# A change to a kernel

A Trainium2 kernel in Tile for eight cores. Each change is traced through the code before it is run; then its result is given, and at the end why.

## The inputs

From the reference program:

~~~python
kernel_name = 'mk_xattn_seq_d1_seqx_r8_48d724'
~~~

The reference program's inputs, by name, type and shape, before any split over the cores:

~~~text
x: bfloat16 [8, 256, 128]
ctx_768: bfloat16 [8, 1601, 96]
L0_xattn_wq1: bfloat16 [128, 1024]
L0_xattn_wk1: bfloat16 [128, 1024]
L0_xattn_wv1: bfloat16 [128, 1024]
L0_xattn_wo1: bfloat16 [1024, 128]
L0_xattn_bo1: bfloat16 [128]
L0_xattn_g1: bfloat16 [128]
L0_xattn_b1: bfloat16 [128]
L0_xattn_wq2: bfloat16 [128, 1024]
L0_xattn_wk2: bfloat16 [96, 1024]
L0_xattn_wv2: bfloat16 [96, 1024]
L0_xattn_wo2: bfloat16 [1024, 128]
L0_xattn_bo2: bfloat16 [128]
L0_xattn_g2: bfloat16 [128]
L0_xattn_b2: bfloat16 [128]
L0_xattn_w_ff1: bfloat16 [128, 1024]
L0_xattn_b_ff1: bfloat16 [1024]
L0_xattn_w_ff2: bfloat16 [512, 128]
L0_xattn_b_ff2: bfloat16 [128]
L0_xattn_g3: bfloat16 [128]
L0_xattn_b3: bfloat16 [128]
~~~

## The kernel

This version passes the check below.

~~~python
from concourse import bass, mybir
BF = mybir.dt.bfloat16
F32 = mybir.dt.float32
I32 = mybir.dt.int32
ACTF = mybir.ActivationFunctionType
OP = mybir.AluOpType
AX = mybir.AxisListType
ET = mybir.EngineType
ALL = ("core_a", "core_b", "hbm")
def input_shard_spec():
    return {"x": (ALL, None, None), "ctx_768": (ALL, None, None)}
def kernel(tc, ins, outs):
    nc = tc.nc
    out = outs[0]
    W = {k[len("L0_xattn_"):]: v for k, v in ins.items() if k.startswith("L0_xattn_")}
    x_d = ins["x"][0, :, :]
    c_d = ins["ctx_768"][0, :, :]
    with (
        tc.sbuf_pool(name="const", bufs=1) as cp,
        tc.sbuf_pool(name="work", bufs=3) as wp,
    ):
        def ct(shape, dt, name):
            return cp.tile(shape, dt, name=name)
        x_sb = ct([128, 2, 128], BF, "x_sb")
        vt1 = ct([2, 128], BF, "vt1")
        vt = ct([128, 128], BF, "vt")
        ident = ct([128, 128], BF, "ident")
        zw = ct([128, 512], BF, "zw")
        wq1 = ct([128, 1024], BF, "wq1")
        wk1 = ct([128, 1024], BF, "wk1")
        wv1 = ct([128, 1024], BF, "wv1")
        wv2 = ct([96, 1024], BF, "wv2")
        wo1 = ct([128, 8, 128], BF, "wo1")
        wo2 = ct([128, 8, 128], BF, "wo2")
        wf1 = ct([128, 1024], BF, "wf1")
        wf2 = ct([128, 4, 128], BF, "wf2")
        cst = ct([128, 13, 96], BF, "cst")
        ones = ct([128, 1], F32, "ones")
        neg_half = ct([128, 2], F32, "neg_half")
        vcol1 = ct([128, 2], F32, "vcol1")
        vcol = ct([128, 15], F32, "vcol")
        rall = ct([128, 2, 2, 16], F32, "rall")
        hT = ct([128, 256], BF, "hT")
        qT1 = ct([128, 2, 8, 128], BF, "qT1")
        kT1 = ct([128, 8, 256], BF, "kT1")
        v1 = ct([128, 2, 16, 65], BF, "v1")
        condT = ct([96, 13, 124], BF, "condT")
        wqT = ct([128, 8, 128], BF, "wqT")
        wkT = ct([128, 8, 96], BF, "wkT")
        A = ct([128, 16, 96], BF, "A")
        V2 = ct([128, 13, 16, 65], BF, "V2")
        x1 = ct([128, 2, 128], F32, "x1")
        x2 = ct([128, 2, 128], F32, "x2")
        h2T = ct([128, 2, 128], BF, "h2T")
        h3T = ct([128, 2, 128], BF, "h3T")
        QT = ct([96, 2, 16, 128], BF, "QT")
        oT = ct([128, 2, 8, 128], BF, "oT")
        y = ct([128, 2, 128], BF, "y")
        every = ct([128, 8, 256], BF, "every")
        on_s = [ct([128, 1024], BF, f"on_s{t}") for t in range(2)]
        on_x = [ct([128, 1024], BF, f"on_x{t}") for t in range(2)]
        gg0 = ct([128, 512], F32, "gg0")
        as0 = ct([128, 512], F32, "as0")
        ge0 = ct([128, 512], F32, "ge0")
        ge1 = ct([128, 512], F32, "ge1")
        Av = A[:].rearrange("p (a b) c -> p a b c", b=2)
        nc.sync.dma_start(out=x_sb[:], in_=x_d.rearrange("(p t) d -> p t d", t=2))
        h0, h1 = slice(0, 512), slice(512, 1024)
        nc.sync.dma_start(out=wq1[:, h0], in_=W["wq1"][:, h0])
        nc.sync.dma_start(out=wk1[:, h0], in_=W["wk1"][:, h0])
        nc.sync.dma_start(out=vt1[0:1, :], in_=W["g1"][:].unsqueeze(0))
        nc.sync.dma_start(out=vt1[1:2, :], in_=W["b1"][:].unsqueeze(0))
        nc.sync.dma_start(out=cst[0:123, :, :], in_=c_d[0:1599, :].rearrange("(p c) d -> p c d", c=13))
        nc.sync.dma_start(out=cst[123:124, 0:2, :], in_=c_d[1599:1601, :].unsqueeze(0))
        nc.sync.dma_start(out=wq1[:, h1], in_=W["wq1"][:, h1])
        nc.sync.dma_start(out=wk1[:, h1], in_=W["wk1"][:, h1])
        nc.sync.dma_start(out=wv1[:], in_=W["wv1"][:, :])
        nc.sync.dma_start_transpose(out=wkT[:], in_=W["wk2"][:, :])
        nc.sync.dma_start_transpose(out=wqT[:], in_=W["wq2"][:, :])
        nc.sync.dma_start(out=wo1[:], in_=W["wo1"][:, :].rearrange("(c p) d -> p c d", p=128))
        nc.sync.dma_start(out=wv2[:], in_=W["wv2"][:, :])
        nc.sync.dma_start(out=wo2[:], in_=W["wo2"][:, :].rearrange("(c p) d -> p c d", p=128))
        nc.sync.dma_start(out=wf1[:], in_=W["w_ff1"][:, :])
        nc.sync.dma_start(out=wf2[:], in_=W["w_ff2"][:, :].rearrange("(c p) d -> p c d", p=128))
        nc.vector.memset(zw[:], 0.0)
        nc.gpsimd.memset(neg_half[:], -0.5)
        nc.gpsimd.memset(ident[:], 0.0)
        nc.gpsimd.affine_select(out=ident[:], in_=ident[:], compare_op=OP.not_equal, fill=1.0,
                                base=0, pattern=[[-1, 128]], channel_multiplier=1)
        nc.vector.memset(vt[:], 0.0)
        nc.gpsimd.memset(condT[:, 2:13, 123:124], 0.0)
        nc.gpsimd.memset(v1[:, :, :, 64:65], 1.0)
        nc.gpsimd.memset(ones[:], 1.0)
        def sel(r):
            return ident[:, r:r + 1].to_broadcast([128, 128])
        P = {}
        def tile_of(tag, shape, dt, name):
            return P[tag].tile(list(shape), dt, name=name, tag=tag)
        def acc(name, shape=(128, 512), dt=F32):
            return tile_of("acc", shape, dt, name)
        def misc(name, shape=(128, 512), dt=F32):
            return tile_of("misc", shape, dt, name)
        def sct(name, shape=(128, 2, 512), dt=F32):
            return tile_of("sc", shape, dt, name)
        def ccopy(eng, o, i):
            if eng == "a":
                nc.scalar.copy(o, i)
            else:
                nc.vector.tensor_copy(o, i)
        def ln_stats(src, mv):
            st = wp.tile([128, 6], F32, name="bnst")
            nc.vector.bn_stats(out=st[:], in_=src)
            nc.vector.bn_aggr(out=mv, in_=st[:])
        def ln_rstd(var, rs, n):
            ve = wp.tile([128, 2], F32, name="ve")
            nc.vector.tensor_scalar(out=ve[:, 0:n], in0=var, scalar1=1e-5, scalar2=None, op0=OP.add)
            nc.gpsimd.tensor_tensor(out=rs, in0=ve[:, 0:n], in1=neg_half[:, 0:n], op=OP.pow)
        def ln_norm(src, mean, rs):
            nrm = wp.tile([128, 128], BF, name="nrm")
            nc.vector.tensor_scalar(out=nrm[:], in0=src, scalar1=mean, scalar2=rs, op0=OP.subtract, op1=OP.mult)
            return nrm
        def ln_T(nrm, vc, hT_out, ptile, eng="v"):
            pt = ptile("pt", (128, 128), BF)
            nc.tensor.transpose(pt[:], nrm[:], ident[:])
            if eng == "a":
                nc.scalar.activation(hT_out, pt[:], ACTF.Identity, bias=vc[:, 1:2], scale=vc[:, 0:1])
                return
            nc.vector.tensor_scalar(out=hT_out, in0=pt[:], scalar1=vc[:, 0:1], scalar2=vc[:, 1:2],
                                    op0=OP.mult, op1=OP.add)
        def ln_a(src):
            mv = wp.tile([128, 2], F32, name="mv")
            rs = wp.tile([128, 1], F32, name="rs")
            ln_stats(src, mv[:])
            ln_rstd(mv[:, 1:2], rs[:], 1)
            return src, mv, rs
        def ln_b(st, vc, hT_out, ptile):
            src, mv, rs = st
            nrm = ln_norm(src, mv[:, 0:1], rs[:])
            ln_T(nrm, vc, hT_out, ptile)
        def cond_T(c0, n, eng, ptile):
            pc = ptile("pc", (96, 1024), BF)
            for i in range(n):
                rows = 124 if c0 + i < 2 else 123
                nc.tensor.transpose(pc[:, i * 124:i * 124 + rows], cst[0:rows, c0 + i, :], ident[0:rows, 0:rows])
            pcv = pc[:, 0:n * 124].rearrange("p (a b) -> p a b", b=124)
            if c0 < 2:
                ccopy(eng, condT[:, c0:2, :], pcv[:, 0:2 - c0, :])
            c1 = max(c0, 2)
            ccopy(eng, condT[:, c1:c0 + n, 0:123], pcv[:, c1 - c0:n, 0:123])
        v2_done = set()
        def v2_chunk(j, c, eng, ptile):
            pb = ptile("pv2")
            nc.tensor.matmul(pb[0:124, :], lhsT=condT[:, c, :], rhs=wv2[:, j * 512:(j + 1) * 512], start=True, stop=True)
            ccopy(eng, V2[0:124, c, 8 * j:8 * j + 8, 0:64], pb[0:124, :].rearrange("p (h d) -> p h d", d=64))
            v2_done.add((j, c))
        def a_build(p0, par, eng, ptile):
            pa = ptile("pa")
            for i in range(4):
                nc.tensor.matmul(pa[:, i * 96:(i + 1) * 96], lhsT=wqT[par * 64:(par + 1) * 64, p0 + i, :],
                                 rhs=wkT[par * 64:(par + 1) * 64, p0 + i, :], start=True, stop=True)
            ccopy(eng, Av[:, p0:p0 + 4, par, :], pa[:, 0:384].rearrange("p (a c) -> p a c", c=96))
        def k_proj(g, eng, ptile):
            pq = ptile("pk")
            for i in range(2):
                nc.tensor.matmul(pq[:, i * 256:(i + 1) * 256], lhsT=wk1[:, (2 * g + i) * 128:(2 * g + i + 1) * 128], rhs=hT[:], start=True, stop=True)
            ccopy(eng, kT1[:, 2 * g:2 * g + 2, :].rearrange("p a b -> p (a b)"), pq[:])
        def q_proj(t, j, eng, ptile):
            pq = ptile("pq")
            for i in range(4):
                nc.tensor.matmul(pq[:, i * 128:(i + 1) * 128], lhsT=wq1[:, (4 * j + i) * 128:(4 * j + i + 1) * 128],
                                 rhs=hT[:, t * 128:(t + 1) * 128], start=True, stop=True)
            ccopy(eng, qT1[:, t, 4 * j:4 * j + 4, :].rearrange("p a b -> p (a b)"), pq[:])
        def v1_proj(c, j, eng, ptile):
            pb = ptile("pv1")
            nc.tensor.matmul(pb[:], lhsT=hT[:, c * 128:(c + 1) * 128], rhs=wv1[:, j * 512:(j + 1) * 512], start=True, stop=True)
            ccopy(eng, v1[:, c, 8 * j:8 * j + 8, 0:64], pb[:].rearrange("p (h d) -> p h d", d=64))
        def self_scores(t, g, neg=None, warm=0):
            sc = sct("sc1")
            for _ in range(warm):
                nc.tensor.matmul(sc[:, 0, :], lhsT=zw[:, 0:128], rhs=zw[:], start=True, stop=True)
            scv = sc[:].rearrange("p b (c a q) -> p b c a q", c=2, a=2)
            for c in range(2):
                for i in range(2):
                    p = 2 * g + i
                    for par in range(2):
                        sl = slice(par * 64, par * 64 + 64)
                        nc.tensor.matmul(scv[:, par, c, i, :], lhsT=kT1[sl, p, c * 128:(c + 1) * 128],
                                         rhs=qT1[sl, t, p, :], start=True, stop=neg is None)
                        if neg is not None:
                            h = 2 * p + par
                            nc.tensor.matmul(scv[:, par, c, i, :], lhsT=neg["sel"][:, h:h + 1].to_broadcast([128, 128]),
                                             rhs=neg["mT"][:], start=False, stop=True)
            e1 = wp.tile([128, 2, 2, 2, 128], BF, name="e1", bufs=8)
            nc.scalar.activation(e1[:].rearrange("p a b c d -> p (a b c d)"), sc[:].rearrange("p a b -> p (a b)"), ACTF.Exp, scale=0.125)
            return e1
        def norm_out(ac, rr, on, g):
            acv = ac[:, 0:260].rearrange("p (h d) -> p h d", d=65)
            nc.vector.reciprocal(rr, acv[:, :, 64])
            nc.vector.tensor_tensor(out=on[:, g * 256:(g + 1) * 256].rearrange("p (h d) -> p h d", d=64), in0=acv[:, :, 0:64],
                                    in1=rr.unsqueeze(2).to_broadcast([128, 4, 64]), op=OP.mult)
        def self_pv(t, g, e1, on, ptile):
            ac = ptile("ac1")
            first = True
            for c in range(2):
                for i in range(2):
                    for par in range(2):
                        hh = 2 * i + par
                        nc.tensor.matmul(ac[:, hh * 65:(hh + 1) * 65], lhsT=e1[:, par, c, i, :], rhs=v1[:, c, 4 * g + hh, :],
                                         start=first, stop=(c == 1), skip_group_check=True)
                        first = False
            norm_out(ac, rall[:, 0, t, 4 * g:4 * g + 4], on, g)
        def o_T(on, t, i0, n, eng, ptile):
            po = ptile("po", (128, 1024), BF)
            for i in range(n):
                nc.tensor.transpose(po[:, i * 128:(i + 1) * 128], on[:, (i0 + i) * 128:(i0 + i + 1) * 128], ident[:])
            ccopy(eng, oT[:, t, i0:i0 + n, :].rearrange("p a b -> p (a b)"), po[:, 0:n * 128])
        def o_proj(ps, wo, t, i0, n, brow=None, xres=None):
            if brow is not None:
                nc.tensor.matmul(ps, lhsT=sel(brow), rhs=vt[:], start=True, stop=False)
            if xres is not None:
                nc.tensor.matmul(ps, lhsT=ident[:], rhs=xres, start=False, stop=False)
            for i in range(i0, i0 + n):
                nc.tensor.matmul(ps, lhsT=oT[:, t, i, :], rhs=wo[:, i, :], start=False, stop=(i == 7))
        def q2_proj(t, g, eng, ptile):
            pq = ptile("pq2")
            for i in range(4):
                nc.tensor.matmul(pq[0:96, i * 128:(i + 1) * 128], lhsT=A[:, 4 * g + i, :], rhs=h2T[:, t, :], start=True, stop=True)
            ccopy(eng, QT[:, t, 4 * g:4 * g + 4, :].rearrange("p a b -> p (a b)"), pq[0:96, :])
        def dummies(sc, n):
            for _ in range(n):
                nc.tensor.matmul(sc[:, 1, :], lhsT=zw[:, 0:128], rhs=zw[:], start=True, stop=True)
        def x_scores(items, neg=None, sc=None):
            if sc is None:
                sc = sct("sc2")
            for i, (t, g, c) in enumerate(items):
                nc.tensor.matmul(sc[0:124, i, :], lhsT=condT[:, c, :], rhs=QT[:, t, 4 * g:4 * g + 4, :],
                                 start=True, stop=neg is None, skip_group_check=neg is not None)
                if neg is not None:
                    for hh in range(4):
                        h = 4 * g + hh
                        nc.tensor.matmul(sc[0:124, i, hh * 128:(hh + 1) * 128], lhsT=neg["sel"][:, h:h + 1].to_broadcast([128, 124]),
                                         rhs=neg["mT"][:], start=False, stop=True, skip_group_check=True)
            return sc
        def x_exp(sc, items):
            n = len(items)
            e2 = wp.tile([128, 2, 4, 128], BF, name="e2", bufs=16)
            nc.scalar.activation(e2[0:124, 0:n].rearrange("p a b c -> p (a b c)"), sc[0:124, 0:n, :].rearrange("p a b -> p (a b)"), ACTF.Exp, scale=0.125)
            return e2
        acs = {}
        def x_pv(e2, i, item, on):
            t, g, c = item
            if c == 0:
                acs[t, g] = acc("ac2")
            ac = acs[t, g]
            kk = 124 if c < 2 else 123
            for hh in range(4):
                nc.tensor.matmul(ac[:, hh * 65:(hh + 1) * 65], lhsT=e2[0:kk, i, hh, :], rhs=V2[0:kk, c, 4 * g + hh, :],
                                 start=(c == 0 and hh == 0), stop=(c == 12), skip_group_check=True)
            if c == 12:
                norm_out(ac, rall[:, 1, t, 4 * g:4 * g + 4], on, g)
        def ff1_bias(k, ps):
            for i in range(4):
                nc.tensor.matmul(ps[:, i * 128:(i + 1) * 128], lhsT=vt[:], rhs=sel(4 + 4 * k + i),
                                 start=(i == 0), stop=False, skip_group_check=True)
        def ff1_main(t, k, ps):
            for i in range(4):
                f = 4 * k + i
                nc.tensor.matmul(ps[:, i * 128:(i + 1) * 128], lhsT=wf1[:, f * 128:(f + 1) * 128], rhs=h3T[:, t, :],
                                 start=False, stop=True, skip_group_check=True)
        def ff2(t, a_src, ge, po):
            u = wp.tile([128, 4, 128], BF, name="u")
            nc.tensor.matmul(po, lhsT=sel(14), rhs=vt[:], start=True, stop=False)
            for hf in range(2):
                fs = slice(256 * hf, 256 * hf + 256)
                nc.vector.tensor_tensor(out=u[:, 2 * hf:2 * hf + 2, :].rearrange("p a b -> p (a b)"), in0=a_src[:, fs], in1=ge[:, fs], op=OP.mult)
                for i in range(2 * hf, 2 * hf + 2):
                    nc.tensor.matmul(po, lhsT=u[:, i, :], rhs=wf2[:, i, :], start=False, stop=(i == 3))
            nc.vector.tensor_tensor(out=y[:, t, :], in0=po, in1=x2[:, t, :], op=OP.add)
        with (
            tc.manual_schedule(engines={ET.PE, ET.Activation, ET.DVE, ET.Pool}),
            tc.psum_pool(name="sc", bufs=2) as P["sc"],
            tc.psum_pool(name="acc", bufs=2) as P["acc"],
            tc.psum_pool(name="misc", bufs=2) as P["misc"],
        ):
            wt = sct("warm")
            for i in range(8):
                nc.tensor.matmul(wt[:, 0, :], lhsT=zw[:, 0:128], rhs=zw[:], start=True, stop=True)
            mv1 = ct([128, 2, 2], F32, "mv1")
            rs1 = ct([128, 2], F32, "rs1")
            for t in range(2):
                ln_stats(x_sb[:, t, :], mv1[:, t, :])
            ln_rstd(mv1[:, :, 1], rs1[:], 2)
            nrm1 = [ln_norm(x_sb[:, t, :], mv1[:, t, 0:1], rs1[:, t:t + 1]) for t in range(2)]
            nc.gpsimd.memset(V2[:, :, :, 64:65], 1.0)
            for i, n in enumerate(["g2", "b2", "bo1"]):
                r = {"g2": 0, "b2": 1, "bo1": 12}[n]
                nc.gpsimd.dma_start(out=vt[r:r + 1, :], in_=W[n][:].unsqueeze(0))
            nc.gpsimd.dma_start(out=vt[4:12, :], in_=W["b_ff1"][:].rearrange("(a b) -> a b", b=128))
            for r, n in ((2, "g3"), (3, "b3"), (13, "bo2"), (14, "b_ff2")):
                nc.gpsimd.dma_start(out=vt[r:r + 1, :], in_=W[n][:].unsqueeze(0))
            pv = misc("pv", (128, 128), BF)
            nc.tensor.transpose(pv[:, 0:2], vt1[:], ident[0:2, 0:2])
            nc.vector.tensor_copy(vcol1[:], pv[:, 0:2])
            ln_T(nrm1[0], vcol1, hT[:, 0:128], misc)
            ln_T(nrm1[1], vcol1, hT[:, 128:256], misc, "a")
            v2q = [(j, c) for j in range(2) for c in range(13)]
            def v2(eng, ptile=misc, n=1):
                for _ in range(n):
                    if v2q:
                        v2_chunk(*v2q.pop(0), eng, ptile)
            e = {}
            q_proj(0, 0, "a", acc)
            k_proj(0, "v", acc)
            q_proj(0, 1, "a", misc)
            k_proj(1, "v", misc)
            e[0, 0] = self_scores(0, 0)
            v1_proj(1, 1, "a", acc)
            k_proj(2, "v", acc)
            e[0, 1] = self_scores(0, 1)
            k_proj(3, "v", misc)
            v1_proj(0, 0, "v", misc)
            e[0, 2] = self_scores(0, 2)
            v1_proj(1, 0, "v", acc)
            v1_proj(0, 1, "v", acc)
            e[0, 3] = self_scores(0, 3)
            self_pv(0, 0, e[0, 0], on_s[0], misc)
            self_pv(0, 1, e[0, 1], on_s[0], misc)
            q_proj(1, 0, "a", acc)
            self_pv(0, 2, e[0, 2], on_s[0], acc)
            o_T(on_s[0], 0, 0, 4, "v", misc)
            e[1, 0] = self_scores(1, 0)
            self_pv(0, 3, e[0, 3], on_s[0], misc)
            ps1 = acc("ps1")
            o_proj(ps1[:, 0:128], wo1, 0, 0, 4, 12, x_sb[:, 0, :])
            o_T(on_s[0], 0, 4, 4, "v", misc)
            o_proj(ps1[:, 0:128], wo1, 0, 4, 4)
            st = ln_a(ps1[:, 0:128])
            e[1, 1] = self_scores(1, 1)
            a_build(0, 0, "v", misc)
            pvc = misc("pvc", (128, 128), BF)
            nc.tensor.transpose(pvc[:, 0:15], vt[0:15, :], ident[0:15, 0:15])
            nc.vector.tensor_copy(vcol[:], pvc[:, 0:15])
            q_proj(1, 1, "a", acc)
            a_build(0, 1, "a", misc)
            src, mv, rs = st
            nrm = ln_norm(src, mv[:, 0:1], rs[:])
            cond_T(0, 8, "v", misc)
            e[1, 2] = self_scores(1, 2)
            ln_T(nrm, vcol[:, 0:2], h2T[:, 0, :], acc)
            cond_T(8, 5, "a", misc)
            q2_proj(0, 0, "a", misc)
            a_build(4, 0, "v", misc)
            self_pv(1, 0, e[1, 0], on_s[1], acc)
            nc.vector.tensor_copy(x1[:, 0, :], ps1[:, 0:128])
            e[1, 3] = self_scores(1, 3)
            items = [(t, g, c) for t in range(2) for g in range(4) for c in range(13)]
            steps = [items[0:1]] + [items[i:i + 2] for i in range(1, 103, 2)] + [items[103:104]]
            scs = {}
            scs[0] = x_scores(steps[0])
            scs[1] = x_scores(steps[1])
            def a_oproj(t, wo, brow, xres, fin):
                ps = misc("psp")
                o_proj(ps[:, 0:128], wo, t, 0, 8, brow, xres)
                fin(ps[:, 0:128])
            def fin1(ps):
                nc.vector.tensor_copy(x1[:, 1, :], ps)
            def fin2(ps):
                nc.vector.tensor_tensor(out=x2[:, 0, :], in0=ps, in1=x1[:, 0, :], op=OP.add)
            lnst = {}
            def lna(key, src):
                lnst[key] = ln_a(src)
            def lnn(key):
                src, mv, rs = lnst[key]
                lnst[key] = ln_norm(src, mv[:, 0:1], rs[:])
            def lnt(key, vc, o):
                ln_T(lnst[key], vc, o, misc)
            def a_ff1(k, dst):
                ps = misc("pf")
                ff1_bias(k, ps)
                ff1_main(0, k, ps)
                nc.vector.tensor_copy(dst[:], ps[:])
            def L(f, *a):
                return lambda: f(*a)
            closed = {}
            def after(t, g):
                return lambda s: closed.get((t, g), 99) < s
            chains = [
                [(s, None, L(v2, "va"[s % 3 == 1])) for s in range(26)],
                [(0, None, L(a_build, 4, 1, "v", misc)), (1, None, L(q2_proj, 0, 1, "v", misc)),
                 (5, None, L(q2_proj, 0, 2, "v", misc)), (7, None, L(q2_proj, 0, 3, "v", misc))],
                [(2 * g, None, L(self_pv, 1, g, e[1, g], on_s[1], misc)) for g in range(1, 4)] + [
                    (9, None, L(o_T, on_s[1], 1, 0, 8, "v", misc)),
                    (11, None, L(a_oproj, 1, wo1, 12, x_sb[:, 1, :], fin1)),
                    (12, None, L(lna, "b2", x1[:, 1, :])),
                    (13, None, L(lnn, "b2")),
                    (15, None, L(lnt, "b2", vcol[:, 0:2], h2T[:, 1, :])),
                ] + [(16 + 2 * g, None, L(q2_proj, 1, g, "v", misc)) for g in range(4)],
                [(27, after(0, 3), L(o_T, on_x[0], 0, 0, 8, "v", misc)),
                 (29, None, L(a_oproj, 0, wo2, 13, None, fin2)),
                 (30, None, L(lna, "a3", x2[:, 0, :])),
                 (31, None, L(lnn, "a3")),
                 (33, None, L(lnt, "a3", vcol[:, 2:4], h3T[:, 0, :])),
                 (34, None, L(a_ff1, 1, gg0)),
                 (36, None, L(a_ff1, 0, as0))],
                [(33 + 7 * g, after(1, g), L(o_T, on_x[1], 1, 2 * g, 2, "v", misc)) for g in range(3)],
            ]
            pend = []
            v2_old = set(v2_done)
            nst = len(steps)
            for s in range(nst):
                e2 = x_exp(scs.pop(s), steps[s])
                if s + 2 < nst:
                    scs[s + 2] = x_scores(steps[s + 2])
                for i, it in enumerate(steps[s]):
                    pend.append((e2, i, it))
                n = 0
                while pend and n < 4 and (pend[0][2][1] // 2, pend[0][2][2]) in v2_old:
                    a = pend.pop(0)
                    x_pv(*a, on_x[a[2][0]])
                    if a[2][2] == 12:
                        closed[a[2][0], a[2][1]] = s
                    n += 1
                v2_old = set(v2_done)
                for ch in chains:
                    if ch and ch[0][0] <= s and (ch[0][1] is None or ch[0][1](s)):
                        ch.pop(0)[2]()
            assert not pend and not v2q and not any(chains)
            big_a = sct("tail_a")
            big_b = sct("tail_b")
            po = big_a[:, 0, 0:128]
            o_proj(po, wo2, 1, 0, 6, 13)
            ff1_bias(1, big_b[:, 0, :])
            ff1_bias(0, big_b[:, 1, :])
            nc.scalar.activation(ge0[:], gg0[:], ACTF.Gelu)
            o_T(on_x[1], 1, 6, 2, "v", misc)
            o_proj(po, wo2, 1, 6, 2)
            nc.vector.tensor_tensor(out=x2[:, 1, :], in0=po, in1=x1[:, 1, :], op=OP.add)
            st = ln_a(x2[:, 1, :])
            ln_b(st, vcol[:, 2:4], h3T[:, 1, :], acc)
            ff1_main(1, 1, big_b[:, 0, :])
            ff1_main(1, 0, big_b[:, 1, :])
            for hf in range(2):
                fs = slice(256 * hf, 256 * hf + 256)
                nc.scalar.activation(ge1[:, fs], big_b[:, 0, fs], ACTF.Gelu)
            pff = misc("pff")
            ff2(0, as0[:], ge0[:], pff[:, 0:128])
            pff = misc("pff")
            ff2(1, big_b[:, 1, :], ge1[:], pff[:, 0:128])
            yf = y[:].rearrange("p a b -> p (a b)")
            with tc.collective(replica_groups=[list(range(8))], shared_outs=[every[:]], sems=1) as cc:
                (recv,) = cc.sems
                cc.remote_dma_broadcast_einops(every[:], yf, remote_sem=recv, repeat="R p f -> S p R f")
                cc.wait_inc(recv, 16, acquire=[every[:]])
        nc.sync.dma_start(out=out[:, :, :].rearrange("r (p t) d -> p r (t d)", t=2), in_=every[:])
~~~

## The check

Each version is built for the chip and then run in the instruction-level simulator with its race detector on. The run must end, and the outputs must be finite and agree with the reference within bounds. A version can fail by a data race, a semaphore race, a deadlock, NaN or inf, wrong values, a read of memory that it has not written, or a refusal by the build. The simulator fills memory that was never written with NaN and refuses most reads of bytes that still belong to an earlier tile. Tile gives a tile its slot at its first write; tiles of one tag take their slots in the order in which the code first writes them, while other ready work may be reordered; a deadlock over slots is found when the kernel is built. The race detector takes semaphore waits and drains, with what follows from them, as order. Queue order serves between TensorE's matmuls and transposes, except in the row-tile case below; on another engine it does not order a compute instruction's write after an earlier compute instruction's read, whatever the distance. It also counts as data races, when nothing orders them, two engines on one PSUM bank and 32-partition quadrant, reads included; two matmuls from different row tiles of one tiling mode into one bank and quadrant; and two Pool instructions in which different Q7 cores both read or both write the same 16 partitions, the cores being counted from each operand's start partition. A wait on an engine's compute instruction covers its earlier compute instructions. Most reads of SBUF or PSUM bytes last written under another tensor's name are refused, padding included.

## Change 1, to the kernel above

~~~diff
--- before.py
+++ after.py
@@ -23,7 +23,8 @@
             return cp.tile(shape, dt, name=name)
         x_sb = ct([128, 2, 128], BF, "x_sb")
         vt1 = ct([2, 128], BF, "vt1")
-        vt = ct([128, 128], BF, "vt")
+        vta = ct([3, 128], BF, "vta")
+        vtb = ct([12, 128], BF, "vtb")
         ident = ct([128, 128], BF, "ident")
         zw = ct([128, 512], BF, "zw")
         wq1 = ct([128, 1024], BF, "wq1")
@@ -38,7 +39,8 @@
         ones = ct([128, 1], F32, "ones")
         neg_half = ct([128, 2], F32, "neg_half")
         vcol1 = ct([128, 2], F32, "vcol1")
-        vcol = ct([128, 15], F32, "vcol")
+        vcol2 = ct([128, 2], F32, "vcol2")
+        vcol3 = ct([128, 2], F32, "vcol3")
         rall = ct([128, 2, 2, 16], F32, "rall")
         hT = ct([128, 256], BF, "hT")
         qT1 = ct([128, 2, 8, 128], BF, "qT1")
@@ -70,11 +72,11 @@
         nc.sync.dma_start(out=wk1[:, h0], in_=W["wk1"][:, h0])
         nc.sync.dma_start(out=vt1[0:1, :], in_=W["g1"][:].unsqueeze(0))
         nc.sync.dma_start(out=vt1[1:2, :], in_=W["b1"][:].unsqueeze(0))
-        nc.sync.dma_start(out=cst[0:123, :, :], in_=c_d[0:1599, :].rearrange("(p c) d -> p c d", c=13))
-        nc.sync.dma_start(out=cst[123:124, 0:2, :], in_=c_d[1599:1601, :].unsqueeze(0))
         nc.sync.dma_start(out=wq1[:, h1], in_=W["wq1"][:, h1])
         nc.sync.dma_start(out=wk1[:, h1], in_=W["wk1"][:, h1])
         nc.sync.dma_start(out=wv1[:], in_=W["wv1"][:, :])
+        nc.sync.dma_start(out=cst[0:123, :, :], in_=c_d[0:1599, :].rearrange("(p c) d -> p c d", c=13))
+        nc.sync.dma_start(out=cst[123:124, 0:2, :], in_=c_d[1599:1601, :].unsqueeze(0))
         nc.sync.dma_start_transpose(out=wkT[:], in_=W["wk2"][:, :])
         nc.sync.dma_start_transpose(out=wqT[:], in_=W["wq2"][:, :])
         nc.sync.dma_start(out=wo1[:], in_=W["wo1"][:, :].rearrange("(c p) d -> p c d", p=128))
@@ -87,12 +89,11 @@
         nc.gpsimd.memset(ident[:], 0.0)
         nc.gpsimd.affine_select(out=ident[:], in_=ident[:], compare_op=OP.not_equal, fill=1.0,
                                 base=0, pattern=[[-1, 128]], channel_multiplier=1)
-        nc.vector.memset(vt[:], 0.0)
         nc.gpsimd.memset(condT[:, 2:13, 123:124], 0.0)
         nc.gpsimd.memset(v1[:, :, :, 64:65], 1.0)
         nc.gpsimd.memset(ones[:], 1.0)
-        def sel(r):
-            return ident[:, r:r + 1].to_broadcast([128, 128])
+        def sel(rows, r):
+            return ident[0:rows, r:r + 1].to_broadcast([rows, 128])
         P = {}
         def tile_of(tag, shape, dt, name):
             return P[tag].tile(list(shape), dt, name=name, tag=tag)
@@ -148,11 +149,20 @@
             c1 = max(c0, 2)
             ccopy(eng, condT[:, c1:c0 + n, 0:123], pcv[:, c1 - c0:n, 0:123])
         v2_done = set()
+        deferred = []
         def v2_chunk(j, c, eng, ptile):
             pb = ptile("pv2")
             nc.tensor.matmul(pb[0:124, :], lhsT=condT[:, c, :], rhs=wv2[:, j * 512:(j + 1) * 512], start=True, stop=True)
-            ccopy(eng, V2[0:124, c, 8 * j:8 * j + 8, 0:64], pb[0:124, :].rearrange("p (h d) -> p h d", d=64))
-            v2_done.add((j, c))
+            def evac():
+                ccopy(eng, V2[0:124, c, 8 * j:8 * j + 8, 0:64], pb[0:124, :].rearrange("p (h d) -> p h d", d=64))
+                v2_done.add((j, c))
+            if eng == "a":
+                deferred.append(evac)
+            else:
+                evac()
+        def flush():
+            while deferred:
+                deferred.pop(0)()
         def a_build(p0, par, eng, ptile):
             pa = ptile("pa")
             for i in range(4):
@@ -174,10 +184,10 @@
             pb = ptile("pv1")
             nc.tensor.matmul(pb[:], lhsT=hT[:, c * 128:(c + 1) * 128], rhs=wv1[:, j * 512:(j + 1) * 512], start=True, stop=True)
             ccopy(eng, v1[:, c, 8 * j:8 * j + 8, 0:64], pb[:].rearrange("p (h d) -> p h d", d=64))
-        def self_scores(t, g, neg=None, warm=0):
+        def self_scores(t, g, neg=None):
+            return self_exp(self_mm(t, g, neg))
+        def self_mm(t, g, neg=None):
             sc = sct("sc1")
-            for _ in range(warm):
-                nc.tensor.matmul(sc[:, 0, :], lhsT=zw[:, 0:128], rhs=zw[:], start=True, stop=True)
             scv = sc[:].rearrange("p b (c a q) -> p b c a q", c=2, a=2)
             for c in range(2):
                 for i in range(2):
@@ -190,6 +200,8 @@
                             h = 2 * p + par
                             nc.tensor.matmul(scv[:, par, c, i, :], lhsT=neg["sel"][:, h:h + 1].to_broadcast([128, 128]),
                                              rhs=neg["mT"][:], start=False, stop=True)
+            return sc
+        def self_exp(sc):
             e1 = wp.tile([128, 2, 2, 2, 128], BF, name="e1", bufs=8)
             nc.scalar.activation(e1[:].rearrange("p a b c d -> p (a b c d)"), sc[:].rearrange("p a b -> p (a b)"), ACTF.Exp, scale=0.125)
             return e1
@@ -216,7 +228,7 @@
             ccopy(eng, oT[:, t, i0:i0 + n, :].rearrange("p a b -> p (a b)"), po[:, 0:n * 128])
         def o_proj(ps, wo, t, i0, n, brow=None, xres=None):
             if brow is not None:
-                nc.tensor.matmul(ps, lhsT=sel(brow), rhs=vt[:], start=True, stop=False)
+                nc.tensor.matmul(ps, lhsT=sel(*brow[1:]), rhs=brow[0][:], start=True, stop=False)
             if xres is not None:
                 nc.tensor.matmul(ps, lhsT=ident[:], rhs=xres, start=False, stop=False)
             for i in range(i0, i0 + n):
@@ -260,7 +272,7 @@
                 norm_out(ac, rall[:, 1, t, 4 * g:4 * g + 4], on, g)
         def ff1_bias(k, ps):
             for i in range(4):
-                nc.tensor.matmul(ps[:, i * 128:(i + 1) * 128], lhsT=vt[:], rhs=sel(4 + 4 * k + i),
+                nc.tensor.matmul(ps[:, i * 128:(i + 1) * 128], lhsT=vtb[:], rhs=sel(12, 2 + 4 * k + i),
                                  start=(i == 0), stop=False, skip_group_check=True)
         def ff1_main(t, k, ps):
             for i in range(4):
@@ -269,7 +281,7 @@
                                  start=False, stop=True, skip_group_check=True)
         def ff2(t, a_src, ge, po):
             u = wp.tile([128, 4, 128], BF, name="u")
-            nc.tensor.matmul(po, lhsT=sel(14), rhs=vt[:], start=True, stop=False)
+            nc.tensor.matmul(po, lhsT=sel(12, 11), rhs=vtb[:], start=True, stop=False)
             for hf in range(2):
                 fs = slice(256 * hf, 256 * hf + 256)
                 nc.vector.tensor_tensor(out=u[:, 2 * hf:2 * hf + 2, :].rearrange("p a b -> p (a b)"), in0=a_src[:, fs], in1=ge[:, fs], op=OP.mult)
@@ -292,12 +304,11 @@
             ln_rstd(mv1[:, :, 1], rs1[:], 2)
             nrm1 = [ln_norm(x_sb[:, t, :], mv1[:, t, 0:1], rs1[:, t:t + 1]) for t in range(2)]
             nc.gpsimd.memset(V2[:, :, :, 64:65], 1.0)
-            for i, n in enumerate(["g2", "b2", "bo1"]):
-                r = {"g2": 0, "b2": 1, "bo1": 12}[n]
-                nc.gpsimd.dma_start(out=vt[r:r + 1, :], in_=W[n][:].unsqueeze(0))
-            nc.gpsimd.dma_start(out=vt[4:12, :], in_=W["b_ff1"][:].rearrange("(a b) -> a b", b=128))
-            for r, n in ((2, "g3"), (3, "b3"), (13, "bo2"), (14, "b_ff2")):
-                nc.gpsimd.dma_start(out=vt[r:r + 1, :], in_=W[n][:].unsqueeze(0))
+            for r, n in enumerate(["bo1", "g2", "b2"]):
+                nc.gpsimd.dma_start(out=vta[r:r + 1, :], in_=W[n][:].unsqueeze(0))
+            nc.gpsimd.dma_start(out=vtb[2:10, :], in_=W["b_ff1"][:].rearrange("(a b) -> a b", b=128))
+            for r, n in ((0, "g3"), (1, "b3"), (10, "bo2"), (11, "b_ff2")):
+                nc.gpsimd.dma_start(out=vtb[r:r + 1, :], in_=W[n][:].unsqueeze(0))
             pv = misc("pv", (128, 128), BF)
             nc.tensor.transpose(pv[:, 0:2], vt1[:], ident[0:2, 0:2])
             nc.vector.tensor_copy(vcol1[:], pv[:, 0:2])
@@ -313,8 +324,8 @@
             k_proj(0, "v", acc)
             q_proj(0, 1, "a", misc)
             k_proj(1, "v", misc)
+            v1_proj(1, 1, "a", acc)
             e[0, 0] = self_scores(0, 0)
-            v1_proj(1, 1, "a", acc)
             k_proj(2, "v", acc)
             e[0, 1] = self_scores(0, 1)
             k_proj(3, "v", misc)
@@ -328,36 +339,44 @@
             q_proj(1, 0, "a", acc)
             self_pv(0, 2, e[0, 2], on_s[0], acc)
             o_T(on_s[0], 0, 0, 4, "v", misc)
-            e[1, 0] = self_scores(1, 0)
             self_pv(0, 3, e[0, 3], on_s[0], misc)
             ps1 = acc("ps1")
-            o_proj(ps1[:, 0:128], wo1, 0, 0, 4, 12, x_sb[:, 0, :])
-            o_T(on_s[0], 0, 4, 4, "v", misc)
-            o_proj(ps1[:, 0:128], wo1, 0, 4, 4)
+            o_proj(ps1[:, 0:128], wo1, 0, 0, 4, (vta, 3, 0), x_sb[:, 0, :])
+            e[1, 0] = self_scores(1, 0)
+            o_T(on_s[0], 0, 4, 2, "v", misc)
+            o_proj(ps1[:, 0:128], wo1, 0, 4, 2)
+            o_T(on_s[0], 0, 6, 2, "v", misc)
+            o_proj(ps1[:, 0:128], wo1, 0, 6, 2)
             st = ln_a(ps1[:, 0:128])
+            pvc = misc("pvc", (128, 128), BF)
+            nc.tensor.transpose(pvc[:, 0:3], vta[:], ident[0:3, 0:3])
+            nc.vector.tensor_copy(vcol2[:], pvc[:, 1:3])
+            cond_T(0, 8, "a", acc)
             e[1, 1] = self_scores(1, 1)
             a_build(0, 0, "v", misc)
-            pvc = misc("pvc", (128, 128), BF)
-            nc.tensor.transpose(pvc[:, 0:15], vt[0:15, :], ident[0:15, 0:15])
-            nc.vector.tensor_copy(vcol[:], pvc[:, 0:15])
-            q_proj(1, 1, "a", acc)
-            a_build(0, 1, "a", misc)
+            a_build(0, 1, "v", misc)
+            cond_T(8, 5, "a", acc)
             src, mv, rs = st
             nrm = ln_norm(src, mv[:, 0:1], rs[:])
-            cond_T(0, 8, "v", misc)
-            e[1, 2] = self_scores(1, 2)
-            ln_T(nrm, vcol[:, 0:2], h2T[:, 0, :], acc)
-            cond_T(8, 5, "a", misc)
+            dummies(P["sc"].tile([128, 2, 512], F32, name="scd", tag="sc"), 2)
+            ln_T(nrm, vcol2, h2T[:, 0, :], misc)
+            q_proj(1, 1, "a", misc)
             q2_proj(0, 0, "a", misc)
+            nc.vector.tensor_copy(x1[:, 0, :], ps1[:, 0:128])
+            self_pv(1, 0, e[1, 0], on_s[1], misc)
             a_build(4, 0, "v", misc)
-            self_pv(1, 0, e[1, 0], on_s[1], acc)
-            nc.vector.tensor_copy(x1[:, 0, :], ps1[:, 0:128])
-            e[1, 3] = self_scores(1, 3)
             items = [(t, g, c) for t in range(2) for g in range(4) for c in range(13)]
             steps = [items[0:1]] + [items[i:i + 2] for i in range(1, 103, 2)] + [items[103:104]]
+            seq = [("x", it) for it in steps]
+            seq.insert(2, ("s", 3))
+            seq.insert(1, ("s", 2))
+            def produce(n):
+                if n < len(seq):
+                    kind, a = seq[n]
+                    scs[n] = x_scores(a) if kind == "x" else self_mm(1, a)
             scs = {}
-            scs[0] = x_scores(steps[0])
-            scs[1] = x_scores(steps[1])
+            produce(0)
+            produce(1)
             def a_oproj(t, wo, brow, xres, fin):
                 ps = misc("psp")
                 o_proj(ps[:, 0:128], wo, t, 0, 8, brow, xres)
@@ -374,6 +393,10 @@
                 lnst[key] = ln_norm(src, mv[:, 0:1], rs[:])
             def lnt(key, vc, o):
                 ln_T(lnst[key], vc, o, misc)
+            def vc3():
+                pc3 = misc("pc3", (128, 128), BF)
+                nc.tensor.transpose(pc3[:, 0:2], vtb[0:2, :], ident[0:2, 0:2])
+                nc.vector.tensor_copy(vcol3[:], pc3[:, 0:2])
             def a_ff1(k, dst):
                 ps = misc("pf")
                 ff1_bias(k, ps)
@@ -382,53 +405,61 @@
             def L(f, *a):
                 return lambda: f(*a)
             closed = {}
+            def b_pv(g):
+                self_pv(1, g, e[1, g], on_s[1], misc)
             def after(t, g):
                 return lambda s: closed.get((t, g), 99) < s
             chains = [
                 [(s, None, L(v2, "va"[s % 3 == 1])) for s in range(26)],
                 [(0, None, L(a_build, 4, 1, "v", misc)), (1, None, L(q2_proj, 0, 1, "v", misc)),
                  (5, None, L(q2_proj, 0, 2, "v", misc)), (7, None, L(q2_proj, 0, 3, "v", misc))],
-                [(2 * g, None, L(self_pv, 1, g, e[1, g], on_s[1], misc)) for g in range(1, 4)] + [
+                [(2 * g, None, L(b_pv, g)) for g in range(1, 4)] + [
                     (9, None, L(o_T, on_s[1], 1, 0, 8, "v", misc)),
-                    (11, None, L(a_oproj, 1, wo1, 12, x_sb[:, 1, :], fin1)),
+                    (11, None, L(a_oproj, 1, wo1, (vta, 3, 0), x_sb[:, 1, :], fin1)),
                     (12, None, L(lna, "b2", x1[:, 1, :])),
                     (13, None, L(lnn, "b2")),
-                    (15, None, L(lnt, "b2", vcol[:, 0:2], h2T[:, 1, :])),
+                    (15, None, L(lnt, "b2", vcol2, h2T[:, 1, :])),
                 ] + [(16 + 2 * g, None, L(q2_proj, 1, g, "v", misc)) for g in range(4)],
                 [(27, after(0, 3), L(o_T, on_x[0], 0, 0, 8, "v", misc)),
-                 (29, None, L(a_oproj, 0, wo2, 13, None, fin2)),
+                 (29, None, L(a_oproj, 0, wo2, (vtb, 12, 10), None, fin2)),
                  (30, None, L(lna, "a3", x2[:, 0, :])),
+                 (30, None, L(vc3)),
                  (31, None, L(lnn, "a3")),
-                 (33, None, L(lnt, "a3", vcol[:, 2:4], h3T[:, 0, :])),
+                 (33, None, L(lnt, "a3", vcol3, h3T[:, 0, :])),
                  (34, None, L(a_ff1, 1, gg0)),
                  (36, None, L(a_ff1, 0, as0))],
                 [(33 + 7 * g, after(1, g), L(o_T, on_x[1], 1, 2 * g, 2, "v", misc)) for g in range(3)],
             ]
             pend = []
             v2_old = set(v2_done)
-            nst = len(steps)
-            for s in range(nst):
-                e2 = x_exp(scs.pop(s), steps[s])
-                if s + 2 < nst:
-                    scs[s + 2] = x_scores(steps[s + 2])
-                for i, it in enumerate(steps[s]):
+            s = 0
+            for n, (kind, a) in enumerate(seq):
+                if kind == "s":
+                    e[1, a] = self_exp(scs.pop(n))
+                    produce(n + 2)
+                    continue
+                e2 = x_exp(scs.pop(n), a)
+                flush()
+                produce(n + 2)
+                for i, it in enumerate(a):
                     pend.append((e2, i, it))
-                n = 0
-                while pend and n < 4 and (pend[0][2][1] // 2, pend[0][2][2]) in v2_old:
-                    a = pend.pop(0)
-                    x_pv(*a, on_x[a[2][0]])
-                    if a[2][2] == 12:
-                        closed[a[2][0], a[2][1]] = s
-                    n += 1
+                m = 0
+                while pend and m < 4 and (pend[0][2][1] // 2, pend[0][2][2]) in v2_old:
+                    b = pend.pop(0)
+                    x_pv(*b, on_x[b[2][0]])
+                    if b[2][2] == 12:
+                        closed[b[2][0], b[2][1]] = s
+                    m += 1
                 v2_old = set(v2_done)
                 for ch in chains:
                     if ch and ch[0][0] <= s and (ch[0][1] is None or ch[0][1](s)):
                         ch.pop(0)[2]()
+                s += 1
             assert not pend and not v2q and not any(chains)
             big_a = sct("tail_a")
             big_b = sct("tail_b")
             po = big_a[:, 0, 0:128]
-            o_proj(po, wo2, 1, 0, 6, 13)
+            o_proj(po, wo2, 1, 0, 6, (vtb, 12, 10))
             ff1_bias(1, big_b[:, 0, :])
             ff1_bias(0, big_b[:, 1, :])
             nc.scalar.activation(ge0[:], gg0[:], ACTF.Gelu)
@@ -436,7 +467,7 @@
             o_proj(po, wo2, 1, 6, 2)
             nc.vector.tensor_tensor(out=x2[:, 1, :], in0=po, in1=x1[:, 1, :], op=OP.add)
             st = ln_a(x2[:, 1, :])
-            ln_b(st, vcol[:, 2:4], h3T[:, 1, :], acc)
+            ln_b(st, vcol3, h3T[:, 1, :], acc)
             ff1_main(1, 1, big_b[:, 0, :])
             ff1_main(1, 0, big_b[:, 1, :])
             for hf in range(2):
~~~

### Trace

1. Hunks in order.
 - `vt` becomes `vta` [3,128] and `vtb` [12,128]. `vcol` becomes `vcol2` and `vcol3`, [128,2] each.
 - The `cst` loads move behind `wv1`.
 - The memset of `vt` goes, and `sel` takes a row count.
 - `v2_chunk` puts ScalarE evacuations into `deferred`, and `flush()` runs them.
 - `self_scores` splits into `self_mm` and `self_exp`.
 - `o_proj`, `ff1_bias` and `ff2` use K=3 or K=12 bias operands.
 - The vector-row DMAs are renumbered, and `v1_proj(1, 1)` moves up.
 - The middle section is reordered, with changed tags and two dummy matmuls in an `sc` tile.
 - `seq` mixes the self scores 2 and 3 into the steps.
 - `vc3` and `b_pv` are added, and the main loop is rewritten.

2. Are all rows of the new tiles written before they are read, now that the memset is gone? `enumerate(["bo1", "g2", "b2"])` writes `vta` rows 0, 1, 2. `vtb[2:10, :]` takes `b_ff1`, and rows 0, 1, 10, 11 take g3, b3, bo2, b_ff2. That is rows 0 to 11 without a hole, all issued before the first reader.

3. Do the selectors pick the right rows?
 - `(vta, 3, 0)` gives `ident[0:3, 0:1]` broadcast to [3,128] against `vta[:]`, so every output row is `vta[0]`, bo1.
 - `(vtb, 12, 10)` gives bo2, and `sel(12, 11)` gives b_ff2.
 - In `ff1_bias`, `2 + 4 * k + i` runs 2..5 for k=0 and 6..9 for k=1. Out[m,n] is `vtb[r, m]`, b_ff1 block 4k+i, matching `f` in `ff1_main`.

4. Are the column vectors right? `pvc[:, 0:3]` is the transpose of `vta[:]`. `pvc[:, 1:3]` is g2, b2, so `vcol2` has scale then bias, as `ln_T` reads them. Three bf16 outputs are an odd count: the Trainium skill's PSUM page says that a transpose pairs the last slot with zero. Element 3 becomes zero and nobody reads it. The VectorE read starts at byte 2 of the bank, and the same page allows reads at a multiple of the element size. `vc3` transposes `vtb[0:2, :]`, giving g3, b3, and stands before `lnt "a3"` in its chain.

5. Is a K=3 or K=12 matmul followed by K=128 matmuls in one bank a row-tile race? All the short ones start at partition 0, so there is one small row tile, and the others use the full array. The check names "different row tiles of one tiling mode", and only row 0 of the small mode appears in such a bank. The self scores with K=64 at rows 0 and 64 still go to separate banks through `scv[:, par, ...]`. The first bias matmul has start=True and M=128, so it clears the bank's bits on all four quadrants. Later ones overwrite or add as the bits say, so the sums hold.

6. Does the middle section deadlock over `acc`? `ps1` holds one slot until `nc.vector.tensor_copy(x1[:, 0, :], ...)`. Meanwhile `cond_T(0, 8, "a", acc)` and `cond_T(8, 5, "a", acc)` both need the other slot. The first is read by ScalarE copies, which wait on nothing later, so its slot comes free and the second takes it. A strict alternation would instead want the slot of `ps1`, whose release stands behind a VectorE `ln_T` needing a later TensorE transpose. Tile allocates from a free pool, so no alternation is forced.

7. Engine orders there.
 - TensorE: cond_T(0,8), scores(1,1), two a_build, cond_T(8,5), dummies, the `nrm` transpose, q_proj(1,1), q2_proj, self_pv(1,0), a_build.
 - VectorE: stats, `vcol2`, two a_build copies, `nrm`, `h2T`, `x1`, norm_out, a_build copy.
 - ScalarE: cond copies, exp(1,1), cond copies, q copy, q2 copy.
 Each wait points backwards in this listing. The `misc` tiles are drained one after another.

8. Is the `scd` tile harmful? It writes bank 1 of an `sc` slot from `zw`, which is zeroed, and has no reader. The next owner reads only what it writes: `x_exp` takes `sc[0:124, 0:n, :]`, and the single-item step has n=1.

9. The sequence by hand. The steps are x0, x1, x2, .... `insert(2, ("s", 3))`, then `insert(1, ("s", 2))`, give x0, s2, x1, s3, x2, .... `produce(0)` and `produce(1)` fill two `sc` slots. At n=0, exp(x0) comes before `produce(2)`, and so on, so each slot's reader precedes its next writer. `self_mm(1, 2)` needs heads p=4,5 of `qT1[:, 1]`, from `q_proj(1, 1)`, issued before. `self_scores(1, 1)` needs p=2,3, from `q_proj(1, 0)`. `e[1, 2]` exists from n=1, and `b_pv(2)` looks it up at s=4. `e[1, 3]` exists from n=3, and `b_pv(3)` comes at s=6. The eight `e1` tiles fit bufs=8.

10. Can deferral lock `misc`? At s=1 the chunk is "a": its matmul fills a slot, and the copy waits for the next x step. Other chains of s=1, such as `q2_proj(0, 1, "v")`, cycle through the second slot with VectorE readers. The ScalarE copy comes after the next `x_exp`, whose scores TensorE already has queued ahead of these chain matmuls. An "s" entry in between uses only `sc`. So even a matmul waiting for the held slot is served.

11. Does `x_pv` read `V2` before its deferred copy is issued? `v2_done.add` is inside `evac`, and `v2_old` is taken at a step's end, so the reader is traced after the copy. The last chunk, s=25, has 25 % 3 == 1 and is "a"; it is flushed at s=26, enters `v2_old` there, and item (0,2,12) goes at s=27 with (0,3,0..2).

12. Does the delay break the end assertion or `e2`? Item (0,3,12) closes at s=30, so chain 3 runs at s=31..38, below 53 steps. The backlog at s=27 spans items 38 to 54, tiles 19 to 27: nine of sixteen. At four per step against two produced, it is gone by about s=34. (1,2,12), item 90, closes near s=45, so the last `o_T` of chain 4 runs at about s=47. `pend`, `v2q` and the chains end empty, and `deferred` emptied at s=26.

13. Remaining places. `o_T` with i0=4 and 6 reads on_s[0] columns from g=2 and g=3, both computed. `o_proj(..., 6, 2)` stops at i=7. The `cst` loads still precede their readers, and Tile tracks them. No reference to `vt`, `vcol` or `nst` is left. SBUF use barely changes.

14. Weighing: no fault stands. The riskiest new access is the held `misc` slot of a deferred chunk, closed by `flush()` directly after `x_exp(scs.pop(n), a)`, whose scores were produced two entries earlier. Next is the short-K bias in a shared bank, which has a single small row tile. The forecast is a pass.

Verdict before the run: it passes the check (chance of passing: 88 in 100).

### Result

The version passed the check.

## Why change 1 passed

A near version deadlocked:

~~~text
concourse.bass_interp.DeadlockException: Deadlock detected!
Tile sc1_501 (needed by I-502, InstMatmult from kernel.py::197) is waiting for a slot of tag 'sc' of pool 'sc' (bufs=2); all of that tag's slots are held by sc2_485, sc2_498.
If the tiles on a line above must be live at the same time, raise bufs= for their tag or give some of them another tag.
Core 0, ins I-503, InstMatmult from kernel.py::197 deadlocked waiting for instruction I-502, InstMatmult from kernel.py::197 to start in instruction I-503
Core 0, ins I-504, InstMatmult from kernel.py::197 deadlocked waiting for instruction I-503, InstMatmult from kernel.py::197 to start in instruction I-504
[cut]
~~~

From that version to this one (the hunks that bear on the fault; 2 others are left out):

~~~diff
--- before.py
+++ after.py
@@ -185,8 +185,8 @@
             nc.tensor.matmul(pb[:], lhsT=hT[:, c * 128:(c + 1) * 128], rhs=wv1[:, j * 512:(j + 1) * 512], start=True, stop=True)
             ccopy(eng, v1[:, c, 8 * j:8 * j + 8, 0:64], pb[:].rearrange("p (h d) -> p h d", d=64))
-        def self_scores(t, g, neg=None, warm=0):
+        def self_scores(t, g, neg=None):
+            return self_exp(self_mm(t, g, neg))
+        def self_mm(t, g, neg=None):
             sc = sct("sc1")
-            for _ in range(warm):
-                nc.tensor.matmul(sc[:, 0, :], lhsT=zw[:, 0:128], rhs=zw[:], start=True, stop=True)
             scv = sc[:].rearrange("p b (c a q) -> p b c a q", c=2, a=2)
             for c in range(2):
@@ -201,4 +201,6 @@
                             nc.tensor.matmul(scv[:, par, c, i, :], lhsT=neg["sel"][:, h:h + 1].to_broadcast([128, 128]),
                                              rhs=neg["mT"][:], start=False, stop=True)
+            return sc
+        def self_exp(sc):
             e1 = wp.tile([128, 2, 2, 2, 128], BF, name="e1", bufs=8)
             nc.scalar.activation(e1[:].rearrange("p a b c d -> p (a b c d)"), sc[:].rearrange("p a b -> p (a b)"), ACTF.Exp, scale=0.125)
@@ -366,9 +368,14 @@
             items = [(t, g, c) for t in range(2) for g in range(4) for c in range(13)]
             steps = [items[0:1]] + [items[i:i + 2] for i in range(1, 103, 2)] + [items[103:104]]
+            seq = [("x", it) for it in steps]
+            seq.insert(2, ("s", 3))
+            seq.insert(1, ("s", 2))
+            def produce(n):
+                if n < len(seq):
+                    kind, a = seq[n]
+                    scs[n] = x_scores(a) if kind == "x" else self_mm(1, a)
             scs = {}
-            scs[0] = x_scores(steps[0])
-            e[1, 2] = self_scores(1, 2)
-            scs[1] = x_scores(steps[1])
-            e[1, 3] = self_scores(1, 3)
+            produce(0)
+            produce(1)
             def a_oproj(t, wo, brow, xres, fin):
                 ps = misc("psp")
@@ -424,23 +433,27 @@
             pend = []
             v2_old = set(v2_done)
-            nst = len(steps)
-            for s in range(nst):
-                e2 = x_exp(scs.pop(s), steps[s])
+            s = 0
+            for n, (kind, a) in enumerate(seq):
+                if kind == "s":
+                    e[1, a] = self_exp(scs.pop(n))
+                    produce(n + 2)
+                    continue
+                e2 = x_exp(scs.pop(n), a)
                 flush()
-                if s + 2 < nst:
-                    scs[s + 2] = x_scores(steps[s + 2])
-                for i, it in enumerate(steps[s]):
+                produce(n + 2)
+                for i, it in enumerate(a):
                     pend.append((e2, i, it))
-                n = 0
-                while pend and n < 4 and (pend[0][2][1] // 2, pend[0][2][2]) in v2_old:
-                    a = pend.pop(0)
-                    x_pv(*a, on_x[a[2][0]])
-                    if a[2][2] == 12:
-                        closed[a[2][0], a[2][1]] = s
-                    n += 1
+                m = 0
+                while pend and m < 4 and (pend[0][2][1] // 2, pend[0][2][2]) in v2_old:
+                    b = pend.pop(0)
+                    x_pv(*b, on_x[b[2][0]])
+                    if b[2][2] == 12:
+                        closed[b[2][0], b[2][1]] = s
+                    m += 1
                 v2_old = set(v2_done)
                 for ch in chains:
                     if ch and ch[0][0] <= s and (ch[0][1] is None or ch[0][1](s)):
                         ch.pop(0)[2]()
+                s += 1
             assert not pend and not v2q and not any(chains)
             big_a = sct("tail_a")
~~~

The place that could most easily have broken is the two-slot `sc` tag, in which self scores 2 and 3 of the second half now alternate with the first cross scores. `produce(0)` and `produce(1)` fill both slots, and each later `produce(n + 2)` stands after the `x_exp` or `self_exp` that reads entry n. So no third `sc` tile is written in the code before the reader of the oldest one. The sequence starts x0, s2, x1, s3, x2, and at most two entries are live.

The near version wrote `scs[0] = x_scores(steps[0])`, a complete `self_scores(1, 2)`, `scs[1] = x_scores(steps[1])` and then `self_scores(1, 3)`. The tile of `self_scores(1, 2)` is freed by its own exp, but the two x tiles are read only in the later loop. Its message says the same: `sc1_501` waits for a slot of tag `sc` with bufs=2, held by `sc2_485` and `sc2_498`, which are steps 0 and 1: `x_scores` alone names its tile `sc2`, and no other call of it stands before the last self score. The `x_exp` that would free a slot comes after the matmuls of `sc1_501` and the exp of that tile in a manual schedule of TensorE and ScalarE. The rule comes from the message: with every slot of a tag held, the next tile waits. The build found this, so no program reached a chip.

The trace in hindsight. The forecast was right. Step 9 decided it: it ran x0, s2, x1, s3, x2 and found each slot's reader before its next writer.

Recounted against the code: `vta` 3 rows, `vtb` 12 rows, 26 chunks with s=25 on ScalarE, flush at s=26, items 38 to 54 pending at s=27, in nine e2 tiles (19 to 27). Item (0,3,12) is index 51 and closes at s=30.

Step 6 rested on a guess about the builder: "Tile allocates from a free pool, so no alternation is forced". The pass settles that doubt about `acc`, and step 10's about a deferred chunk holding a `misc` slot.

To carry over. When a manually scheduled software pipeline gains another producer on a shared tag, count the tiles written whose last use is still to come at each new first write. With bufs=2, a third waits for the last use, read or write, of one of the two, and that use must not stand behind the third's own reader in the manual schedule of its engine.
